# A change to a kernel

A Trainium2 kernel in raw Bass. Each change is traced through the code before it is run; then its result is given, and at the end why.

## The inputs

From the reference program:

~~~python
kernel_name = 'mk_conv_preact_d4_conv_nchw384_d9e6d1'
~~~

The reference program's inputs, by name, type and shape:

~~~text
x: float32 [8, 384, 32, 32]
L0_conv_w_qkv: float32 [1152, 384]
L0_conv_w_proj: float32 [384, 384]
L0_conv_b_proj: float32 [384]
L1_conv_ln1_g: float32 [384]
L1_conv_ln1_b: float32 [384]
L1_conv_Lambda: float32 [192, 2]
L1_conv_Bmat: float32 [192, 384, 2]
L1_conv_Cmat: float32 [384, 192, 2]
L1_conv_D: float32 [384]
L1_conv_log_step: float32 [192]
L1_conv_ln2_g: float32 [384]
L1_conv_ln2_b: float32 [384]
L1_conv_W_enc: float32 [768, 384]
L1_conv_W_dec: float32 [384, 384]
L2_conv_w77: float32 [384, 1, 7, 7]
L2_conv_b77: float32 [384]
L2_conv_w53: float32 [384, 1, 5, 3]
L2_conv_b53: float32 [384]
L2_conv_w35: float32 [384, 1, 3, 5]
L2_conv_b35: float32 [384]
L2_conv_w7w: float32 [384, 1, 1, 7]
L2_conv_w7h: float32 [384, 1, 7, 1]
L2_conv_w5w: float32 [384, 1, 1, 5]
L2_conv_w5h: float32 [384, 1, 5, 1]
L3_conv_Wk: float32 [384, 384]
L3_conv_Wv: float32 [384, 384]
L3_conv_Wr: float32 [384, 384]
L3_conv_Wo: float32 [384, 384]
L3_conv_ln_g: float32 [384]
L3_conv_ln_b: float32 [384]
L3_conv_w_param: float32 [384]
L3_conv_u: float32 [384]
L3_conv_conv_w: float32 [384, 384, 3, 3]
L3_conv_bn_g: float32 [384]
L3_conv_bn_b: float32 [384]
L3_conv_gamma_g: float32 [1, 384, 1, 1]
L3_conv_gamma_s: float32 [1, 384, 1, 1]
~~~

## The kernel

This version passes the check below. Parts that the changes do not touch are left out, as marked.

~~~python
from contextlib import ExitStack
import numpy as np
import concourse.bass as bass
from concourse import mybir
F32 = mybir.dt.float32
F32R = mybir.dt.float32r
ALU = mybir.AluOpType
ACT = mybir.ActivationFunctionType
AX = mybir.AxisListType
P = 128
HALF = 512
BANKS = 8
# ... lines 13 to 15 left out
    def __init__(self, sem, per=None, head=0):
        self.sem, self.per, self.head, self.count = sem, per, head, 0
    def next(self):
        self.count += 1
        return self.sem
# ... lines 21 to 23 left out
    def at(self, nth, i=None):
        assert self.per is None or nth <= self.per
        if i is None:
            return nth
        assert nth + self.head >= 1
        return i * self.per + nth + self.head
# ... lines 30 to 35 left out
def as_f32(ap):
    return ap.bitcast(F32)
def turn_weights(nc, name, ident, pieces, loads):
    with ExitStack() as ctx:
        turned_psum = ctx.enter_context(nc.psum_tensor(name + "_turning", [P, 4, HALF], F32))
        loaded = ctx.enter_context(nc.semaphore(name + "_loaded"))
        turned = Signal(ctx.enter_context(nc.semaphore(name + "_turned")))
        kept = [Signal(ctx.enter_context(nc.semaphore(f"{name}_kept{n}"))) for n in range(2)]
        block = ctx.enter_context(nc.Block())
        @block.sync
        def _(sp):
            for tile, source in loads:
                sp.dma_start(tile, source).then_inc(loaded, 16)
# ... lines 49 to 59 left out
        def keep(eng, copy, parity):
            for n, (blocks, target) in enumerate(pieces):
                if n % 2 == parity:
                    eng.wait_ge(turned.sem, turned.at(n + 1))
                    rows, cols = blocks[0].shape
                    source = turned_psum[0:cols, n % 4, 0:len(blocks) * rows]
                    if len(target.shape) == 3:
                        source = source.rearrange("p (a b) -> p a b", b=target.shape[2])
                    copy(target, source).then_inc(kept[parity].next(), 1)
        @block.scalar
        def _(act):
            act.wait_ge(loaded, 16 * len(loads))
            keep(act, nc.scalar.copy, 0)
# ... lines 73 to 78 stand in the diff
        block = ctx.enter_context(nc.Block())
        @block.gpsimd
        def _(pool):
# ... lines 82 to 94 left out
class GroupNorm:
    STEPS = 15
    def __init__(self, nc, sb, turn, name):
        self.nc, self.turn = nc, turn
        self.stats = sb(name + "_stats", [P, 6, 6], F32)
        self.both = sb(name + "_both", [P, 2], F32)
        self.moments = sb(name + "_moments", [P, 2], F32)
        self.var = sb(name + "_var", [P, 1], F32)
# ... lines 103 to 113 stand in the diff
        dve.wait_ge(step.sem, step.now(i))
        nc.vector.scalar_tensor_tensor(both[:, 1:2], both[:, 0:1], both[:, 0:1], both[:, 1:2],
                                                       ALU.mult, ALU.add).then_inc(ready.next(), 1)
# ... lines 117 to 134 left out
HEAD = 48
HEADS = 8
B, C, T = 8, 384, 1024
CT = C // P
def attention_layer(nc, const, x_in, x_out, w_qkv, w_proj, b_proj):
    SCALE = HEAD ** -0.5
    KEYS = T // P
    UNITS = 2 * KEYS
# ... lines 143 to 163 stand in the diff
                nc.sbuf_tensor("v_rows", [P, CT, C], F32) as v_rows, \
                nc.sbuf_tensor("proj_rows", [P, CT, HEADS, 64], F32) as proj_rows:
            with nc.semaphore("pad_zero") as pad_zero, nc.Block() as block:
                @block.vector
                def _(dve):
                    nc.vector.memset(proj_rows[:, :, :, :], 0.0).then_inc(pad_zero, 1)
                    nc.vector.memset(qk_rows[:, :, :], 0.0).then_inc(pad_zero, 1)
                    dve.wait_ge(pad_zero, 2)
            pieces, loads = [], [(v_rows[:, :, :], w_qkv[2 * C:3 * C].rearrange("(r p) c -> p r c", p=P)),
                                 (proj_b[:, :], b_proj.rearrange("(p t) -> p t", t=CT))]
            for which in range(2):
                for odd in range(2):
                    loads.append((qk_rows[64 * odd:64 * odd + HEAD, which * PAIRS:(which + 1) * PAIRS, :],
                                  w_qkv[which * C:(which + 1) * C].rearrange("(j s d) c -> s d j c", s=2, d=HEAD)[odd]))
# ... lines 178 to 228 stand in the diff
        max_turned = signal("max_turned", HEADS, 1)
# ... lines 230 to 242 stand in the diff
        y_made = signal("y_made", 2 * CT, 2 * CT)
        filled = signal("filled")
        turned_ident = signal("turned_ident")
        def slot(n):
            return m_psum[:, 2 * n:2 * n + 2, :].rearrange("p a b -> p (a b)")
        def nth(number, per_one, i):
            return (number - (i is not None)) * per_one
# ... lines 250 to 312 stand in the diff
                at = nth(pair, 1, i)
                act.wait_ge(qk_made.sem, qk_made.at(2 * at + part + 1, i))
# ... lines 315 to 325 stand in the diff
                if i is not None:
                    act.wait_ge(max_placed, (i * HEADS + g) * 16)
                nc.scalar.copy(max_row[MAX_ROW:MAX_ROW + 1, :], slot(0)[MAX_ROW:MAX_ROW + 1, :]).then_inc(max_copied.next(), 1)
# ... lines 329 to 337 stand in the diff
                    nc.scalar.copy(v[:, tile, :, 0:HEAD], m_psum[:, 2 * (tile % 2), 0:C].rearrange(
                        "p (h d) -> p h d", d=HEAD)).then_inc(v_kept.next(), 1)
            def group_rstd(i):
# ... lines 341 to 349 left out
            with act.Fori(0, B) as i:
                for h in range(HEADS):
                    for n in range(UNITS):
# ... lines 353 to 360 left out
                            copy_max(h + 1, i)
                        if n == 1 and h > 0:
# ... lines 363 to 374 stand in the diff
            dve.sem_inc(*pair_done.lead())
# ... lines 376 to 384 stand in the diff
            def normalise(t, i):
# ... lines 386 to 393 stand in the diff
            def split(pair, part, i):
                at = nth(pair, 1, i)
                for odd in range(2):
                    s = (2 * pair + odd) % SLOTS
                    dve.wait_ge(qk_high.sem, qk_high.at(4 * at + 2 * part + odd + 1, i))
                    rows = HEAD if part == 0 else 64
                    source = slot(part)[64 * odd:64 * odd + rows, :]
# ... lines 401 to 410 left out
            def low_values(tile, i):
                dve.wait_ge(v_kept.sem, v_kept.at(tile + 1, i))
                source = m_psum[:, 2 * (tile % 2), 0:C].rearrange("p (h d) -> p h d", d=HEAD)
                nc.vector.tensor_tensor(v[:, tile, :, 64:64 + HEAD], source, as_f32(v[:, tile, :, 0:HEAD]),
# ... lines 415 to 435 stand in the diff
                row_max(0, tile, None)
            for tile in range(KEYS):
                low_values(tile, None)
# ... lines 439 to 463 stand in the diff
                                                    ALU.subtract).then_inc(vector_low.next(), 1)
                add_low(HEADS - 1, 0, i)
# ... lines 466 to 482 stand in the diff
            pe.sem_inc(*weighed.lead())
            pe.wait_ge(filled.sem, filled.at(ALL_FILLED))
            pe.wait_ge(turned_ident.sem, turned_ident.at(1))
            def groups(i):
                pe.wait_ge(gn_moments.sem, gn_moments.at(1, i))
                gn.tensor_groups(pe, m_psum[:, 2, 0:2], const["group_mean"]).then_inc(gn_groups.next(), 1)
            def values(i):
# ... lines 490 to 511 stand in the diff
                    ins = nc.tensor.matmul(m_psum[:, 2 * (tile % 2) + half, :],
                                           q_all[:, g % SLOTS, tile * P:(tile + 1) * P],
# ... lines 514 to 532 left out
            def weigh(u, i):
                h, n = u // UNITS, u % UNITS
                tile, half = n // 2, n % 2
                if n < 2:
                    pe.wait_ge(o_added.sem, o_added.at(2 * (h - 1) + n + 1, i))
# ... lines 538 to 556 stand in the diff
            project_qk(0, 1, None)
            for tile in range(KEYS):
# ... lines 559 to 564 left out
            with pe.Fori(0, B) as i:
                for u in range(N):
                    h, n = u // UNITS, u % UNITS
# ... lines 568 to 577 stand in the diff
                    if n == TURN_AT:
                        turn_max(h + 1, i)
                    if h % 2 == 0 and n == K_AT:
                        pe.wait_ge(max_copied.sem, max_copied.at(h + 1, i))
# ... lines 582 to 594 stand in the diff
                weigh(N - 1, i)
# ... lines 596 to 616 stand in the diff
        self.nc, self.mean_psum, self.var_psum, self.col_mean = nc, mean_psum, var_psum, col_mean
        self.inv = inv
# ... lines 619 to 627 left out
        cols = x[:, :, half * HALF:(half + 1) * HALF]
        return self.nc.vector.tensor_tensor(cols, cols, self.over_tiles(self.mean_psum[:, half, :]), ALU.subtract)
    def scalar_square(self, squares, x, half):
        cols = slice(half * HALF, (half + 1) * HALF)
# ... lines 632 to 637 left out
        cols = x[:, :, half * HALF:(half + 1) * HALF]
        return self.nc.vector.tensor_tensor(cols, cols, self.over_tiles(self.inv[:, half, :]), ALU.mult)
def s5_layer(nc, const, x_in, x_out, moments_out, w):
    TILES, J = 4, 2
    STATES = w["log_step"].shape[0]
# ... lines 643 to 647 left out
    RING = 4
    with ExitStack() as ctx:
        def sb(name, shape, dt=F32):
            return ctx.enter_context(nc.sbuf_tensor(name, shape, dt))
        def signal(name, per=None, head=0):
            return Signal(ctx.enter_context(nc.semaphore(name)), per, head)
# ... lines 654 to 657 left out
        rows = {n: sb(n + "_c", [P, CT]) for n in ("ln1_g", "ln1_b", "ln2_g", "ln2_b", "D")}
# ... lines 659 to 661 left out
        gn = GroupNorm(nc, sb, const["turn"], "gn1")
        xin = sb("xin1", [P, CT * T])
        xres = sb("xres1", [P, CT, T])
# ... lines 665 to 672 left out
        psum = ctx.enter_context(nc.psum_tensor("psum1", [P, RING, HALF], F32))
# ... lines 674 to 676 left out
        x_loaded, res_loaded, stored = (ctx.enter_context(nc.semaphore(n)) for n in ("x_loaded1", "res_loaded1", "stored1"))
# ... lines 678 to 687 left out
        count, times, high, low, whole = u[:, 0, :].bitcast(mybir.dt.int32), u[:, 1, :], u[:, 2, :], u[:, 3, :], z[:, 0, :]
# ... lines 689 to 695 left out
        with nc.cleanup_on_exit(), ExitStack() as setup:
            lam_loaded, b_loaded, c_loaded, w_loaded, params = (nc.alloc_semaphore(n) for n in (
                "lam_loaded", "b_loaded", "c_loaded", "w_loaded", "params"))
            counted, v, s, mixed, bar, turned, kept = (Signal(nc.alloc_semaphore(n)) for n in (
# ... lines 700 to 723 left out
            def _(pool):
                pool.iota(count, pattern=[[1, T]], base=0, channel_multiplier=0).then_inc(counted.next(), 1)
                pool.wait_ge(c_loaded, 16)
                for k in range(2):
                    for part in range(2):
                        source = c_rows[:, :, 2 * P + (part + k) % 2:2 * STATES:2]
                        pool.tensor_copy(c_mix[:, :, k, part * REST:(part + 1) * REST], source).then_inc(mixed.next(), 1)
# ... lines 731 to 846 left out
                        ins = nc.tensor.transpose(psum[:, n % RING, m * P:(m + 1) * P], source, const["ident"])
                    ins.then_inc(turned.next(), 1)
        xin_free = signal("xin_free1")
        step = signal("step1")
        act_step = signal("act_step1")
        gn_moments, gn_groups, gn_var, gn_rstd, gn_shift = (signal(n + "1", 1) for n in (
            "gn_moments", "gn_groups", "gn_var", "gn_rstd", "gn_shift"))
# ... lines 854 to 892 left out
        block = ctx.enter_context(nc.Block())
# ... lines 894 to 1200 left out
    S = 32
# ... lines 1202 to 1207 left out
        def sb(name, shape, dt=F32):
            return ctx.enter_context(nc.sbuf_tensor(name, shape, dt))
        def signal(name, per=None, head=0):
            return Signal(ctx.enter_context(nc.semaphore(name)), per, head)
        moments = sb("moments2", [P, B, 2])
        var, rstd, shift = (sb(n + "2", [P, B]) for n in ("var", "rstd", "shift"))
# ... lines 1214 to 1230 left out
            def _(sp):
                sp.wait_ge(tap_made.sem, tap_made.at(1))
                sp.dma_start(padded_dram.rearrange("t p a b -> p t (a b)"),
                             padded[:, :, :, :].rearrange("p t a b -> p t (a b)")).then_inc(tap_written, 16)
                sp.wait_ge(tap_written, 16)
# ... lines 1236 to 1248 left out
            def _(pool):
                pool.memset(bands[:, :, :, :, :], 0.0)
            @block.tensor
            def _(pe):
                nc.tensor.matmul(psum[:, 0, 0, 0:2 * B], const["group_mean"],
                                                   both[:, :, :].rearrange("p b e -> p (b e)"), start=True, stop=True).then_inc(grouped.next(), 1)
# ... lines 1255 to 1289 left out
        xn = sb("xn2", [P, 2, T])
# ... lines 1291 to 1293 left out
        x_loaded, stored = (ctx.enter_context(nc.semaphore(n)) for n in ("x_loaded2", "stored2"))
        band_loaded = [ctx.enter_context(nc.semaphore(f"band_loaded{n}")) for n in range(2)]
        normed = signal("normed", B, B)
        turned = signal("turned", B, B)
        PAIRS = GROUP // 2
# ... lines 1299 to 1302 left out
        def slot(ap, t):
            if isinstance(t, int):
                return ap[:, t % 2]
            names = "b c d e"[:2 * len(ap.shape) - 5]
            return ap[:, bass.ds(t % 2, 1)].rearrange(f"p a {names} -> p (a b) {names[2:]}")
        block = ctx.enter_context(nc.Block())
# ... lines 1309 to 1338 left out
            def normalise(b, t):
                if b == 0:
                    act.wait_ge(x_loaded, 16 if t is None else t * 16 + 32)
                if b >= 2:
                    act.wait_ge(turned.sem, turned.at(b - 1, t))
                source = slot(xb, 0 if t is None else t + 1)
                nc.scalar.activation(xn[:, b % 2, :], source[:, b, :], ACT.Identity,
                                     scale=rstd[:, b:b + 1], bias=shift[:, b:b + 1]).then_inc(normed.next(), 1)
# ... lines 1347 to 1403 left out
    S, CAP, LN_EPS, NEG = 32, 40.0, 1e-5, -1e38
    SLOTS, BANK = 3, 6
    with ExitStack() as ctx:
        def sb(name, shape, dt=F32):
            return ctx.enter_context(nc.sbuf_tensor(name, shape, dt))
        def signal(name, per=None, head=0):
            return Signal(ctx.enter_context(nc.semaphore(name)), per, head)
# ... lines 1411 to 1413 left out
        cols = {n: sb(n + "_3", [P, CT]) for n in names}
# ... lines 1415 to 1439 left out
            def _(dve):
                g0, g1, g2, minus = conv_w[:, :, :, 0, :], conv_w[:, :, :, 1, :], conv_w[:, :, :, 3, :], conv_w[:, :, :, 2, :]
                nc.vector.tensor_tensor(minus, g0, g2, ALU.add).then_inc(prepared, 1)
                dve.wait_ge(prepared, 1)
                nc.vector.tensor_tensor(minus, minus, g1, ALU.subtract).then_inc(prepared, 1)
                dve.wait_ge(prepared, 2)
                nc.vector.scalar_tensor_tensor(g1, minus, 0.5, g1, ALU.mult, ALU.add).then_inc(prepared, 1)
                dve.wait_ge(prepared, 3)
                nc.vector.tensor_scalar(minus, minus, 0.5, None, ALU.mult)
        with nc.Block() as block:
            @block.scalar
            def _(act):
                nc.scalar.activation(fade[:, :], cols["w_param"][:, :], ACT.Exp).then_inc(prepared, 1)
            @block.vector
            def _(dve):
                nc.vector.memset(eps[:, :], LN_EPS)
                nc.vector.memset(top[:, :], CAP)
                nc.vector.tensor_scalar(cap[:, :], cols["u"][:, :], -1.0, CAP, ALU.mult, ALU.add)
                nc.vector.tensor_scalar(bn_scale[:, :], cols["bn_g"][:, :], 1.0 / np.sqrt(1.0 + 1e-5), None, ALU.mult)
                nc.vector.tensor_scalar(bn_minus[:, :], cols["bn_g"][:, :], -1.0 / np.sqrt(1.0 + 1e-5), None, ALU.mult)
                dve.wait_ge(prepared, 4)
                nc.vector.tensor_scalar(decay[:, :], fade[:, :], -1.0, None, ALU.mult)
        gn = GroupNorm(nc, sb, const["turn"], "gn3")
        xin = sb("xin3", [P, CT * T])
        xres = sb("xres3", [P, CT, T])
# ... lines 1465 to 1483 left out
        RING = run("kv", 0, 6) + run("conv", 0, 1) + run("kv", 6, 10) + run("conv", 1, 2) + run("kv", 10, 12) + run("conv", 2, 7) + \
# ... lines 1485 to 1490 left out
        x_loaded, res_loaded, stored = (ctx.enter_context(nc.semaphore(n)) for n in ("x_loaded3", "res_loaded3", "stored3"))
        xin_free = signal("xin_free3")
        framed = signal("framed")
        step = signal("step3", 10 + CT, 10)
        act_step = signal("act_step3", 1 + 2 + ITEMS, 1)
        gn_moments, gn_groups, gn_var, gn_rstd, gn_shift, xp_made = (signal(n + "3", 1, 1) for n in (
            "gn_moments", "gn_groups", "gn_var", "gn_rstd", "gn_shift", "xp_made"))
# ... lines 1498 to 1542 left out
        block = ctx.enter_context(nc.Block())
# ... lines 1544 to 1557 left out
        def _(pool):
            pool.memset(xp[:, :, :, :], 0.0).then_inc(framed.next(), 1)
            for tile, value in ((num[:, :], 0.0), (den[:, :], 0.0), (to_f[:, 0, :], NEG), (to_f[:, 1, :], NEG), (to_f[:, 2, :], NEG)):
                pool.memset(tile[:, 0:1], value).then_inc(framed.next(), 1)
                pool.memset(tile[:, T + 1:T + 2], value).then_inc(framed.next(), 1)
# ... lines 1563 to 1911 left out
        const = {name: tile[:, :] for name, tile in tiles.items()}
# ... lines 1913 to 1938 left out
~~~

## The check

Each version is built for the chip and then run in the instruction-level simulator with its race detector on. The run must end, and the outputs must be finite and agree with the reference within bounds. A version can fail by a data race, a semaphore race, a deadlock, NaN or inf, wrong values, a read of memory that it has not written, or a refusal by the build. The simulator fills memory that was never written with NaN and refuses most reads of bytes that still belong to an earlier tile. The race detector takes semaphore waits and drains, with what follows from them, as order. Queue order serves between TensorE's matmuls and transposes, except in the row-tile case below; on another engine it does not order a compute instruction's write after an earlier compute instruction's read, whatever the distance. It also counts as data races, when nothing orders them, two engines on one PSUM bank and 32-partition quadrant, reads included; two matmuls from different row tiles of one tiling mode into one bank and quadrant; and two Pool instructions in which different Q7 cores both read or both write the same 16 partitions, the cores being counted from each operand's start partition. A wait on an engine's compute instruction covers its earlier compute instructions. Most reads of SBUF or PSUM bytes last written under another tensor's name are refused, padding included.

## Change 1, to the kernel above

~~~diff
--- before.py
+++ after.py
@@ -73,6 +73,46 @@
         @block.vector
         def _(dve):
             keep(dve, nc.vector.tensor_copy, 1)
+def split_weights(nc, name, ident, pieces, loads):
+    with ExitStack() as ctx:
+        turned_psum = ctx.enter_context(nc.psum_tensor(name + "_turning", [P, 4, HALF], F32))
+        loaded = ctx.enter_context(nc.semaphore(name + "_loaded"))
+        turned, high_kept, low_kept = (Signal(ctx.enter_context(nc.semaphore(f"{name}_{n}"))) for n in ("turned", "high", "low"))
+        block = ctx.enter_context(nc.Block())
+        def source_of(n):
+            blocks = pieces[n][0]
+            rows, cols = blocks[0].shape
+            return turned_psum[0:cols, n % 4, 0:len(blocks) * rows]
+        split = [n for n, (_, targets) in enumerate(pieces) if len(targets) == 2]
+        @block.sync
+        def _(sp):
+            for tile, source in loads:
+                sp.dma_start(tile, source).then_inc(loaded, 16)
+        @block.tensor
+        def _(pe):
+            pe.wait_ge(loaded, 16 * len(loads))
+            for n, (blocks, _) in enumerate(pieces):
+                if n >= 4:
+                    pe.wait_ge(high_kept.sem, high_kept.at(n - 3))
+                    if n - 4 in split:
+                        pe.wait_ge(low_kept.sem, low_kept.at(split.index(n - 4) + 1))
+                for j, source in enumerate(blocks):
+                    rows, cols = source.shape
+                    ins = nc.tensor.transpose(turned_psum[0:cols, n % 4, j * rows:(j + 1) * rows], source,
+                                              ident[0:rows, 0:rows])
+                ins.then_inc(turned.next(), 1)
+        @block.scalar
+        def _(act):
+            act.wait_ge(loaded, 16 * len(loads))
+            for n, (_, targets) in enumerate(pieces):
+                act.wait_ge(turned.sem, turned.at(n + 1))
+                nc.scalar.copy(targets[0], source_of(n)).then_inc(high_kept.next(), 1)
+        @block.vector
+        def _(dve):
+            for n in split:
+                dve.wait_ge(high_kept.sem, high_kept.at(n + 1))
+                high, low = pieces[n][1]
+                nc.vector.tensor_tensor(low, source_of(n), as_f32(high), ALU.subtract).then_inc(low_kept.next(), 1)
 def make_constants(nc, ident, group_mean, col_mean):
     with ExitStack() as ctx:
         filled = Signal(ctx.enter_context(nc.semaphore("filled")))
@@ -103,11 +143,15 @@
         self.log = sb(name + "_log", [P, 1], F32)
         self.rstd = sb(name + "_rstd", [P, 1], F32)
         self.shift = sb(name + "_shift", [P, 1], F32)
+    def vector_stats(self, x, first, last, step):
+        for n in range(first, last):
+            self.nc.vector.bn_stats(self.stats[:, n, :], x[:, n * HALF:(n + 1) * HALF]).then_inc(step.next(), 1)
     def vector_moments(self, dve, x, step, i, ready):
+        chunks = x.shape[1] // HALF
+        self.vector_stats(x, 0, chunks, step)
+        self.vector_total(dve, chunks, step, i, ready)
+    def vector_total(self, dve, chunks, step, i, ready):
         nc, both = self.nc, self.both
-        chunks = x.shape[1] // HALF
-        for n in range(chunks):
-            nc.vector.bn_stats(self.stats[:, n, :], x[:, n * HALF:(n + 1) * HALF]).then_inc(step.next(), 1)
         dve.wait_ge(step.sem, step.now(i))
         dve.sem_inc(self.turn, 1)
         nc.vector.bn_aggr(both[:, :], self.stats[:, 0:chunks, :].rearrange("p a b -> p (a b)")).then_inc(step.next(), 1)
@@ -143,21 +187,21 @@
     N = HEADS * UNITS
     RING, SLOTS, LAG = 4, 4, 2
     PAIRS = HEADS // 2
-    ALL_FILLED = 10
+    ALL_FILLED = 5
     ROW_UNITS = (2, 3, 4, 5, 6, 7, 8, 9)
     ROWS_AT, TURN_AT, K_AT, Q_AT = ROW_UNITS[0], 11, 12, 14
-    GN_AT = HEADS - 3
-    VECTOR_LOWS = (0, 12, 14)
-    POOL_LOWS = [n for n in range(UNITS) if n not in VECTOR_LOWS]
+    GN_AT = HEADS - 5
+    USED = 2 * HEAD + 16
+    VECTOR_LOWS = [(h, n) for h in range(HEADS) for n in (0, 12, 14) if h > 0 or n > 0]
+    POOL_LOWS = [(h, n) for h in range(HEADS) for n in range(UNITS) if (h, n) not in VECTOR_LOWS]
     ADD_AT, INV_AT, SPREAD_AT = 1, 6, 0
     with ExitStack() as ctx:
         def sb(name, shape, dt=F32):
             return ctx.enter_context(nc.sbuf_tensor(name, shape, dt))
         def signal(name, per=None, head=0):
             return Signal(ctx.enter_context(nc.semaphore(name)), per, head)
-        q_w = sb("q_w", [P, CT, PAIRS, P])
-        k_w = sb("k_w", [P, CT, PAIRS, P])
-        v_w = sb("v_w", [P, CT, C])
+        weights = {name: [sb(f"{name}_w_{part}", [P, CT, cols], F32R) for part in ("hi", "lo")]
+                   for name, cols in (("q", PAIRS * P), ("k", PAIRS * P), ("v", C))}
         proj_w = sb("proj_w", [P, PAIRS, C])
         proj_b = sb("proj_b", [P, CT])
         with nc.sbuf_tensor("qk_rows", [P, 2 * PAIRS, C], F32) as qk_rows, \
@@ -178,51 +222,51 @@
             for m in range(CT):
                 loads.append((proj_rows[:, m, :, 0:HEAD], w_proj.rearrange("(p m) (h d) -> m p h d", m=CT, d=HEAD)[m]))
             for t in range(CT):
-                for w, first in ((q_w, 0), (k_w, PAIRS)):
-                    pieces.append(([qk_rows[:, first + j, t::CT] for j in range(PAIRS)],
-                                   w[:, t, :, :].rearrange("p a b -> p (a b)")))
-                pieces.append(([v_rows[:, r, t::CT] for r in range(CT)], v_w[:, t, :]))
+                for name, first in (("q", 0), ("k", PAIRS)):
+                    pieces.append(([qk_rows[:, first + j, t::CT] for j in range(PAIRS)], [w[:, t, :] for w in weights[name]]))
+                pieces.append(([v_rows[:, r, t::CT] for r in range(CT)], [w[:, t, :] for w in weights["v"]]))
             for pair in range(PAIRS):
                 pieces.append(([proj_rows[:, m, 2 * pair:2 * pair + 2, :].rearrange("p a b -> p (a b)")
-                                for m in range(CT)], proj_w[:, pair, :]))
-            turn_weights(nc, "w0", const["ident"], pieces, loads)
+                                for m in range(CT)], [proj_w[:, pair, :]]))
+            split_weights(nc, "w0", const["ident"], pieces, loads)
         gn = GroupNorm(nc, sb, const["turn"], "gn0")
         xin = sb("xin", [P, CT * T])
-        xres = sb("xres", [P, CT * T])
-        xn = sb("xn", [P, CT, T])
+        xn_hi = sb("xn_hi", [P, CT, T], F32R)
+        xn_lo = sb("xn_lo", [P, CT, T], F32R)
         q_all = sb("q_all", [P, SLOTS, T], F32R)
         k_hi = sb("k_hi", [P, SLOTS, T], F32R)
         k_lo = sb("k_lo", [P, SLOTS, T], F32R)
-        v = sb("v", [P, KEYS, HEADS, P], F32R)
+        v = sb("v", [P, KEYS, HEADS, USED], F32R)
         MAX_ROW = 96
         maxima = sb("maxima", [P, MAX_ROW + KEYS], F32R)
         max_row = sb("max_row", [P, T], F32R)
         probs = sb("probs", [P, RING, HALF])
         probs_hi = sb("probs_hi", [P, RING, HALF], F32R)
         probs_lo = sb("probs_lo", [P, RING, HALF], F32R)
-        o_raw = sb("o_raw", [P, 2, T])
+        heads = sb("heads", [P, PAIRS, T])
         sums_cols = sb("sums_cols", [P, KEYS])
         inv_cols = sb("inv_cols", [P, KEYS])
-        inv_rows = sb("inv_rows", [P, T])
-        spread = sb("spread", [P, P])
-        heads_out = sb("heads_out", [P, PAIRS, T])
+        inv_wide = sb("inv_wide", [P, T])
+        inv_row = nc.dram_tensor("inv_row", [2, T], F32).ap()
         ident_r = sb("ident_r", [P, P], F32R)
         s_psum = ctx.enter_context(nc.psum_tensor("s_psum", [P, 2, HALF], F32))
         o_psum = ctx.enter_context(nc.psum_tensor("o_psum", [P, 2, HALF], F32))
         m_psum = ctx.enter_context(nc.psum_tensor("m_psum", [P, 4, HALF], F32))
         x_loaded, res_loaded, stored, max_placed = (ctx.enter_context(nc.semaphore(n)) for n in
                                                     ("x_loaded", "res_loaded", "stored", "max_placed"))
-        sums_moved, inv_moved = (ctx.enter_context(nc.semaphore(n)) for n in ("sums_moved", "inv_moved"))
+        sums_moved, inv_moved, inv_wide_made, k_again = (ctx.enter_context(nc.semaphore(n)) for n in (
+            "sums_moved", "inv_moved", "inv_wide_made", "k_again"))
         xin_free = signal("xin_free")
         step = signal("step", 10, 10)
         act_step = signal("act_step", 1, 1)
         gn_moments, gn_groups, gn_var, gn_rstd = (signal(n, 1, 1) for n in ("gn_moments", "gn_groups", "gn_var", "gn_rstd"))
+        xn_whole = signal("xn_whole", CT, CT)
+        xn_high = signal("xn_high", CT, CT)
         xn_ready = signal("xn_ready", CT, CT)
         v_made = signal("v_made", KEYS, KEYS)
         v_kept = signal("v_kept", KEYS, KEYS)
         qk_made = signal("qk_made", 2 * PAIRS, 2)
         qk_high = signal("qk_high", 4 * PAIRS, 4)
-        k_again = signal("k_again", 2 * PAIRS, 2)
         qk_low = signal("qk_low", 4 * PAIRS, 4)
         rows_made = signal("rows_made", KEYS * HEADS, KEYS)
         rows_max = signal("rows_max", KEYS * HEADS, KEYS)
@@ -230,13 +274,12 @@
         max_copied = signal("max_copied", HEADS, 1)
         scored = signal("scored", N, LAG)
         exped = signal("exped", N)
-        vector_low = signal("vector_low", HEADS * len(VECTOR_LOWS))
-        pool_low = signal("pool_low", HEADS * len(POOL_LOWS))
+        vector_low = signal("vector_low", len(VECTOR_LOWS))
+        pool_low = signal("pool_low", len(POOL_LOWS))
         weighed = signal("weighed", N, RING)
         o_copied = signal("o_copied", 2 * HEADS)
         o_added = signal("o_added", 2 * HEADS, 2)
         inverted = signal("inverted", HEADS)
-        inv_spread = signal("inv_spread", PAIRS)
         pair_done = signal("pair_done", PAIRS, 2)
         v_low = signal("v_low", KEYS, KEYS)
         projected = signal("projected", 2 * CT)
@@ -250,63 +293,70 @@
         block = ctx.enter_context(nc.Block())
         @block.sync
         def _(sp):
-            sp.sem_inc(stored, 16)
             def place_max(g, i):
                 sp.wait_ge(max_copied.sem, max_copied.at(nth(g, 1, i) + 1, i))
                 sp.dma_start(as_f32(q_all[HEAD:HEAD + 1, g % SLOTS, :]), as_f32(max_row[MAX_ROW:MAX_ROW + 1, :])).then_inc(max_placed, 16)
+            def repeat_k(pair, i):
+                sp.wait_ge(qk_high.sem, qk_high.at(4 * nth(pair, 1, i) + 2, i))
+                for odd in range(2):
+                    s = (2 * pair + odd) % SLOTS
+                    sp.dma_start(as_f32(k_hi[64:128, s, :]), as_f32(k_hi[0:64, s, :])).then_inc(k_again, 16)
             def move_sums(h, i):
                 row = 64 * (h % 2)
                 sp.wait_ge(o_added.sem, o_added.at(2 * h + 2, i))
-                sp.dma_start(sums_cols[:, :], o_raw[row + HEAD:row + HEAD + 1, h // 2 % 2, :].rearrange("a (p j) -> a p j", j=KEYS)).then_inc(sums_moved, 16)
+                sp.dma_start(sums_cols[:, :], heads[row + HEAD:row + HEAD + 1, h // 2, :].rearrange("a (p j) -> a p j", j=KEYS)).then_inc(sums_moved, 16)
                 sp.wait_ge(inverted.sem, inverted.at(h + 1, i))
-                sp.dma_start(inv_rows[row:row + 1, :].rearrange("a (p j) -> a p j", j=KEYS), inv_cols[:, :]).then_inc(inv_moved, 16)
+                sp.dma_start(inv_row[h % 2:h % 2 + 1].rearrange("a (p j) -> (a p) j", j=KEYS), inv_cols[:, :]).then_inc(inv_moved, 16)
+            def widen(h, i):
+                row = 64 * (h % 2)
+                sp.wait_ge(inv_moved, i * (16 * HEADS) + 16 * (h + 1))
+                sp.dma_start(inv_wide[row:row + HEAD, :], inv_row[h % 2:h % 2 + 1].broadcast_to([HEAD, T])).then_inc(inv_wide_made, 16)
+            sp.dma_start(xin[:, :], x_in[0:1].rearrange("a (p t) n -> p (a t n)", t=CT)).then_inc(x_loaded, 16)
+            repeat_k(0, None)
             place_max(0, None)
+            sp.wait_ge(xin_free.sem, 1)
+            sp.dma_start(xin[:, :], x_in[1 % B:1 % B + 1].rearrange("a (p t) n -> p (a t n)", t=CT)).then_inc(x_loaded, 16)
             with sp.Fori(0, B) as i:
-                sp.wait_ge(stored, i * 16 + 16)
-                sp.dma_start(xres[:, :], x_in[bass.ds(i, 1)].rearrange("a (p t) n -> p (a t n)", t=CT)).then_inc(res_loaded, 16)
                 for h in range(HEADS):
                     if h > 0:
                         move_sums(h - 1, i)
+                        widen(h - 1, i)
+                    if h == HEADS - 1:
+                        sp.wait_ge(xin_free.sem, i + 2)
+                        sp.dma_start(xin[:, :], x_in[bass.ds(i, 1)].rearrange("a (p t) n -> p (a t n)", t=CT)).then_inc(res_loaded, 16)
                     place_max(h + 1, i)
+                    if h % 2 == 0:
+                        repeat_k(h // 2 + 1, i)
                 move_sums(HEADS - 1, i)
+                widen(HEADS - 1, i)
                 sp.wait_ge(y_made.sem, y_made.at(2 * CT, i))
-                sp.dma_start(x_out[bass.ds(i, 1)].rearrange("a (p t) n -> p (a t n)", t=CT), xres[:, :]).then_inc(stored, 16)
-            sp.wait_ge(stored, 16 * B + 16)
+                sp.dma_start(x_out[bass.ds(i, 1)].rearrange("a (p t) n -> p (a t n)", t=CT), xin[:, :]).then_inc(stored, 16)
+                sp.wait_ge(stored, i * 16 + 16)
+                sp.dma_start(xin[:, :], x_in[bass.ds((i + 2) % B, 1)].rearrange("a (p t) n -> p (a t n)", t=CT)).then_inc(x_loaded, 16)
+            sp.wait_ge(x_loaded, 16 * (B + 2))
             sp.wait_ge(max_placed, 16 * (HEADS * B + 1))
+            sp.wait_ge(k_again, 32 * (PAIRS * B + 1))
             sp.wait_ge(sums_moved, 16 * HEADS * B)
             sp.wait_ge(inv_moved, 16 * HEADS * B)
+            sp.wait_ge(inv_wide_made, 16 * HEADS * B)
         @block.gpsimd
         def _(pool):
-            pool.dma_start(xin[:, :], x_in[0:1].rearrange("a (p t) n -> p (a t n)", t=CT)).then_inc(x_loaded, 16)
             pool.memset(as_f32(k_lo[:, :, :]), 0.0).then_inc(filled.next(), 1)
             pool.memset(as_f32(maxima[:, :]), 0.0).then_inc(filled.next(), 1)
-            pool.memset(as_f32(v[:, :, :, :]), 0.0).then_inc(filled.next(), 1)
-            pool.memset(spread[:, :], 0.0).then_inc(filled.next(), 1)
-            pool.memset(inv_rows[:, :], 0.0).then_inc(filled.next(), 1)
-            pool.memset(heads_out[:, :, :], 0.0).then_inc(filled.next(), 1)
-            pool.wait_ge(filled.sem, filled.at(6))
-            pool.memset(spread[0:1, 0:64], 1.0).then_inc(filled.next(), 1)
-            pool.memset(spread[64:65, 64:P], 1.0).then_inc(filled.next(), 1)
-            pool.wait_ge(filled.sem, filled.at(8))
+            pool.memset(inv_wide[:, :], 0.0).then_inc(filled.next(), 1)
             pool.memset(as_f32(v[:, :, :, HEAD:64]), 1.0).then_inc(filled.next(), 1)
-            pool.wait_ge(filled.sem, filled.at(9))
+            pool.wait_ge(filled.sem, filled.at(4))
             pool.memset(as_f32(k_lo[32:64, :, :]), 1.0).then_inc(filled.next(), 1)
-            pool.wait_ge(xin_free.sem, 1)
-            pool.dma_start(xin[:, :], x_in[1 % B:1 % B + 1].rearrange("a (p t) n -> p (a t n)", t=CT)).then_inc(x_loaded, 16)
             with pool.Fori(0, B) as i:
                 for h in range(HEADS):
                     for n in range(UNITS):
                         u = h * UNITS + n
-                        if n in POOL_LOWS:
+                        if (h, n) in POOL_LOWS:
                             pool.wait_ge(exped.sem, exped.at(u + 1, i))
                             pool.tensor_tensor(probs_lo[:, u % RING, :], probs[:, u % RING, :], as_f32(probs_hi[:, u % RING, :]),
                                                ALU.subtract).then_inc(pool_low.next(), 1)
-                        if h == GN_AT + 1 and n == ROWS_AT + 1:
-                            pool.wait_ge(xin_free.sem, i + 2)
-                            pool.dma_start(xin[:, :], x_in[bass.ds((i + 2) % B, 1)].rearrange("a (p t) n -> p (a t n)", t=CT)).then_inc(x_loaded, 16)
             assert filled.count == ALL_FILLED
             pool_low.end_of_pass()
-            pool.wait_ge(x_loaded, 16 * (B + 2))
         @block.scalar
         def _(act):
             def split(pair, part, i):
@@ -315,11 +365,6 @@
                 for odd in range(2):
                     target = (k_hi, q_all)[part][0:64, (2 * pair + odd) % SLOTS, :]
                     nc.scalar.copy(target, slot(part)[64 * odd:64 * odd + 64, :]).then_inc(qk_high.next(), 1)
-                if part == 0:
-                    act.wait_ge(qk_high.sem, qk_high.at(4 * at + 2, i))
-                    for odd in range(2):
-                        s = (2 * pair + odd) % SLOTS
-                        nc.scalar.copy(k_hi[64:128, s, :], as_f32(k_hi[0:64, s, :])).then_inc(k_again.next(), 1)
             def copy_max(g, i):
                 at = nth(g, 1, i)
                 act.wait_ge(max_turned.sem, max_turned.at(at + 1, i))
@@ -329,9 +374,9 @@
             def copy_out(h, half, i):
                 row = 64 * (h % 2)
                 act.wait_ge(weighed.sem, weighed.at((h + 1) * UNITS - 1 + half, i))
-                if half == 0 and h % 2 == 0:
-                    act.wait_ge(pair_done.sem, pair_done.at(h // 2 - 1, i))
-                nc.scalar.copy(o_raw[row:row + 64, h // 2 % 2, half * HALF:(half + 1) * HALF], o_psum[0:64, half, :]).then_inc(o_copied.next(), 1)
+                if half == 0 and h == 0:
+                    act.wait_ge(y_made.sem, y_made.at(0, i))
+                nc.scalar.copy(heads[row:row + 64, h // 2, half * HALF:(half + 1) * HALF], o_psum[0:64, half, :]).then_inc(o_copied.next(), 1)
             def keep_values(i):
                 for tile in range(KEYS):
                     act.wait_ge(v_made.sem, v_made.at(tile + 1, i))
@@ -363,12 +408,12 @@
                             copy_out(h - 1, 1, i)
                         if n == 0 and h > 0:
                             copy_out(h - 1, 0, i)
-                        if h == GN_AT and n == UNITS - 3:
+                        if h == GN_AT + 1 and n == UNITS - 3:
                             group_rstd(i)
                 copy_out(HEADS - 1, 0, i)
                 copy_out(HEADS - 1, 1, i)
                 keep_values(i)
-            for s in (act_step, gn_rstd, v_kept, qk_high, k_again, max_copied, exped, o_copied):
+            for s in (act_step, gn_rstd, v_kept, qk_high, max_copied, exped, o_copied):
                 s.end_of_pass()
         @block.vector
         def _(dve):
@@ -376,9 +421,12 @@
             dve.sem_inc(*o_added.lead())
             dve.sem_inc(*y_made.lead())
             dve.wait_ge(filled.sem, filled.at(ALL_FILLED))
+            def measure(first, last, i):
+                if first == 0:
+                    dve.wait_ge(x_loaded, 16 if i is None else i * 16 + 32)
+                gn.vector_stats(xin[:, :], first, last, step)
             def moments(i):
-                dve.wait_ge(x_loaded, 16 if i is None else i * 16 + 32)
-                gn.vector_moments(dve, xin[:, :], step, i, gn_moments)
+                gn.vector_total(dve, 2 * CT, step, i, gn_moments)
             def variance(i):
                 dve.wait_ge(gn_groups.sem, gn_groups.at(1, i))
                 gn.vector_variance(dve, m_psum[:, 2, 0:2], step, i, gn_var)
@@ -386,8 +434,14 @@
                 if t == 0:
                     dve.wait_ge(gn_rstd.sem, gn_rstd.at(1, i))
                     gn.vector_shift(dve, step, i)
-                nc.vector.tensor_scalar(xn[:, t, :], xin[:, t * T:(t + 1) * T], gn.rstd[:, :], gn.shift[:, :],
-                                        ALU.mult, ALU.add).then_inc(xn_ready.next(), 1)
+                at = xin[:, t * T:(t + 1) * T]
+                nc.vector.tensor_scalar(at, at, gn.rstd[:, :], gn.shift[:, :], ALU.mult, ALU.add).then_inc(xn_whole.next(), 1)
+            def split_high(t, i):
+                dve.wait_ge(xn_whole.sem, xn_whole.at(t + 1, i))
+                nc.vector.tensor_copy(xn_hi[:, t, :], xin[:, t * T:(t + 1) * T]).then_inc(xn_high.next(), 1)
+            def split_low(t, i):
+                dve.wait_ge(xn_high.sem, xn_high.at(t + 1, i))
+                nc.vector.tensor_tensor(xn_lo[:, t, :], xin[:, t * T:(t + 1) * T], as_f32(xn_hi[:, t, :]), ALU.subtract).then_inc(xn_ready.next(), 1)
                 if t == CT - 1:
                     dve.wait_ge(xn_ready.sem, xn_ready.at(CT, i))
                     dve.sem_inc(xin_free.sem, 1)
@@ -415,21 +469,26 @@
                                         ALU.subtract).then_inc(v_low.next(), 1)
             def add_low(h, half, i):
                 row = 64 * (h % 2)
-                at = o_raw[row:row + 64, h // 2 % 2, half * HALF:(half + 1) * HALF]
+                at = heads[row:row + HEAD, h // 2, half * HALF:(half + 1) * HALF]
                 dve.wait_ge(o_copied.sem, o_copied.at(2 * h + half + 1, i))
-                nc.vector.tensor_tensor(at, o_psum[64:128, half, :], at, ALU.add).then_inc(o_added.next(), 1)
+                nc.vector.tensor_tensor(at, o_psum[64:64 + HEAD, half, :], at, ALU.add).then_inc(o_added.next(), 1)
             def invert(h, i):
                 dve.wait_ge(sums_moved, i * (16 * HEADS) + (h + 1) * 16)
                 if h > 0:
                     dve.wait_ge(inv_moved, i * (16 * HEADS) + h * 16)
                 nc.vector.reciprocal(inv_cols[:, :], sums_cols[:, :]).then_inc(inverted.next(), 1)
-            def divide(pair, at, i):
-                dve.wait_ge(inv_spread.sem, inv_spread.at(pair + 1, i))
-                nc.vector.tensor_tensor(heads_out[:, pair, :], o_raw[:, pair % 2, :], slot(at), ALU.mult).then_inc(pair_done.next(), 1)
+            def divide(pair, i):
+                dve.wait_ge(inv_wide_made, i * (16 * HEADS) + 16 * (2 * pair + 2))
+                nc.vector.tensor_tensor(heads[:, pair, :], heads[:, pair, :], inv_wide[:, :], ALU.mult).then_inc(pair_done.next(), 1)
+            measure(0, 2 * CT, None)
             moments(None)
             variance(None)
             for t in range(CT):
                 normalise(t, None)
+            for t in range(CT):
+                split_high(t, None)
+            for t in range(CT):
+                split_low(t, None)
             split(0, 0, None)
             split(0, 1, None)
             for tile in range(KEYS):
@@ -439,25 +498,29 @@
             with dve.Fori(0, B) as i:
                 for h in range(HEADS):
                     for n in range(UNITS):
-                        if h == GN_AT and n == 0:
+                        if h == GN_AT and n >= 10:
+                            measure(n - 10, n - 9, i)
+                        if h == GN_AT + 1 and n == 1:
                             moments(i)
-                        if h == GN_AT and n == UNITS - 4:
+                        if h == GN_AT + 1 and n == UNITS - 4:
                             variance(i)
-                        if h == GN_AT and n in (UNITS - 2, UNITS - 1):
-                            normalise(n - UNITS + 2, i)
-                        if h == GN_AT + 1 and n == ROWS_AT - 1:
-                            normalise(2, i)
+                        if (h, n) in ((GN_AT + 2, 0), (GN_AT + 2, 1), (GN_AT + 2, 6)):
+                            normalise((0, 1, 6).index(n), i)
+                        if (h, n) in ((GN_AT + 2, 10), (GN_AT + 2, 13), (GN_AT + 3, 1)):
+                            split_high((10, 13, 1).index(n), i)
+                        if (h, n) in ((GN_AT + 2, 11), (GN_AT + 2, 15), (GN_AT + 3, 10)):
+                            split_low((11, 15, 10).index(n), i)
                         if h % 2 == 0 and n in (K_AT + 1, Q_AT + 1):
                             split(h // 2 + 1, int(n == Q_AT + 1), i)
                         if h > 1 and h % 2 and n == SPREAD_AT + 1:
-                            divide(h // 2 - 1, 0, i)
+                            divide(h // 2 - 1, i)
                         if h > 0 and n in (ADD_AT, ADD_AT + 1):
                             add_low(h - 1, n - ADD_AT, i)
                         if n in ROW_UNITS:
                             row_max(h + 1, ROW_UNITS.index(n), i)
                         if h > 0 and n == INV_AT:
                             invert(h - 1, i)
-                        if n in VECTOR_LOWS:
+                        if (h, n) in VECTOR_LOWS:
                             u = h * UNITS + n
                             dve.wait_ge(exped.sem, exped.at(u + 1, i))
                             nc.vector.tensor_tensor(probs_lo[:, u % RING, :], probs[:, u % RING, :], as_f32(probs_hi[:, u % RING, :]),
@@ -466,17 +529,17 @@
                 add_low(HEADS - 1, 1, i)
                 for tile in range(KEYS):
                     low_values(tile, i)
-                    if tile == KEYS // 2:
+                    if tile == 2:
                         invert(HEADS - 1, i)
-                divide(PAIRS - 1, 1, i)
+                divide(PAIRS - 1, i)
                 dve.wait_ge(res_loaded, i * 16 + 16)
                 for n in range(2 * CT):
                     m, half = n // 2, n % 2
                     dve.wait_ge(projected.sem, projected.at(n + 1, i))
                     cols = slice(m * T + half * HALF, m * T + (half + 1) * HALF)
-                    nc.vector.scalar_tensor_tensor(xres[:, cols], m_psum[:, n % 4, :], proj_b[:, m:m + 1], xres[:, cols],
+                    nc.vector.scalar_tensor_tensor(xin[:, cols], m_psum[:, n % 4, :], proj_b[:, m:m + 1], xin[:, cols],
                                                    ALU.add, ALU.add).then_inc(y_made.next(), 1)
-            for s in (step, gn_moments, gn_var, xn_ready, qk_low, rows_max, vector_low, o_added, v_low, inverted, pair_done, y_made):
+            for s in (step, gn_moments, gn_var, xn_whole, xn_high, xn_ready, qk_low, rows_max, vector_low, o_added, v_low, inverted, pair_done, y_made):
                 s.end_of_pass()
         @block.tensor
         def _(pe):
@@ -490,22 +553,28 @@
                 for tile in range(KEYS):
                     if tile >= 2:
                         pe.wait_ge(v_low.sem, v_low.at(tile - 1, i))
+                    k = 0
                     for t in range(CT):
-                        ins = nc.tensor.matmul(m_psum[:, 2 * (tile % 2), 0:C], xn[:, t, tile * P:(tile + 1) * P],
-                                               v_w[:, t, :], start=(t == 0), stop=(t == CT - 1))
+                        for x, w in ((xn_hi, weights["v"][0]), (xn_hi, weights["v"][1]), (xn_lo, weights["v"][0])):
+                            ins = nc.tensor.matmul(m_psum[:, 2 * (tile % 2), 0:C], x[:, t, tile * P:(tile + 1) * P],
+                                                   w[:, t, :], start=(k == 0), stop=(k == 3 * CT - 1))
+                            k += 1
                     ins.then_inc(v_made.next(), 1)
             def project_qk(pair, part, i):
-                w = (k_w, q_w)[part]
+                high, low = weights[("k", "q")[part]]
                 for half in range(2):
+                    k = 0
                     for t in range(CT):
-                        ins = nc.tensor.matmul(m_psum[:, 2 * part + half, :], w[:, t, pair % PAIRS, :],
-                                               xn[:, t, half * HALF:(half + 1) * HALF], start=(t == 0), stop=(t == CT - 1))
+                        for w, x in ((high, xn_hi), (high, xn_lo), (low, xn_hi)):
+                            ins = nc.tensor.matmul(m_psum[:, 2 * part + half, :], w[:, t, pair % PAIRS * P:(pair % PAIRS + 1) * P],
+                                                   x[:, t, half * HALF:(half + 1) * HALF], start=(k == 0), stop=(k == 3 * CT - 1))
+                            k += 1
                 ins.then_inc(qk_made.next(), 1)
             def row_scores(g, tile, i):
                 if tile == 0:
                     pair = nth(g // 2, 1, i)
                     pe.wait_ge(qk_low.sem, qk_low.at(4 * pair + 4, i))
-                    pe.wait_ge(k_again.sem, k_again.at(2 * pair + 2, i))
+                    pe.wait_ge(k_again, 32 * (g // 2 + 1) + (0 if i is None else i * (32 * PAIRS)))
                 if tile >= 2:
                     pe.wait_ge(rows_max.sem, rows_max.at(nth(g, KEYS, i) + tile - 1, i))
                 for half in range(2):
@@ -538,19 +607,13 @@
                 if u == 0:
                     pe.wait_ge(v_low.sem, v_low.at(0, i))
                 pe.wait_ge(exped.sem, exped.at(u + 1, i))
-                nc.tensor.matmul(o_psum[:, half, :], v[:, tile, h, :], probs_hi[:, u % RING, :], start=(tile == 0), stop=False)
-                if n in VECTOR_LOWS:
-                    pe.wait_ge(vector_low.sem, vector_low.at(h * len(VECTOR_LOWS) + VECTOR_LOWS.index(n) + 1, i))
+                nc.tensor.matmul(o_psum[0:USED, half, :], v[:, tile, h, :], probs_hi[:, u % RING, :], start=(tile == 0), stop=False)
+                if (h, n) in VECTOR_LOWS:
+                    pe.wait_ge(vector_low.sem, vector_low.at(VECTOR_LOWS.index((h, n)) + 1, i))
                 else:
-                    pe.wait_ge(pool_low.sem, pool_low.at(h * len(POOL_LOWS) + POOL_LOWS.index(n) + 1, i))
-                nc.tensor.matmul(o_psum[:, half, :], v[:, tile, h, :], probs_lo[:, u % RING, :], start=False,
+                    pe.wait_ge(pool_low.sem, pool_low.at(POOL_LOWS.index((h, n)) + 1, i))
+                nc.tensor.matmul(o_psum[0:USED, half, :], v[:, tile, h, :], probs_lo[:, u % RING, :], start=False,
                                  stop=(tile == KEYS - 1)).then_inc(weighed.next(), 1)
-            def spread_inverses(pair, at, i):
-                pe.wait_ge(inv_moved, i * (16 * HEADS) + 16 * (2 * pair + 2))
-                for half in range(2):
-                    ins = nc.tensor.matmul(m_psum[:, 2 * at + half, :], spread[:, :], inv_rows[:, half * HALF:(half + 1) * HALF],
-                                           start=True, stop=True)
-                ins.then_inc(inv_spread.next(), 1)
             groups(None)
             pe.wait_ge(xn_ready.sem, xn_ready.at(CT))
             project_qk(0, 0, None)
@@ -568,10 +631,6 @@
                     if n in ROW_UNITS:
                         if n == ROWS_AT and h == 0:
                             pe.wait_ge(y_made.sem, y_made.at(0, i))
-                        if n == ROWS_AT and h == GN_AT + 1:
-                            pe.wait_ge(gn_var.sem, gn_var.at(1, i))
-                        if n == ROWS_AT and h % 2:
-                            pe.wait_ge(pair_done.sem, pair_done.at(h // 2, i))
                         if n == ROWS_AT and h % 2 == 0:
                             pe.wait_ge(max_copied.sem, max_copied.at(h, i))
                         row_scores(h + 1, ROW_UNITS.index(n), i)
@@ -582,13 +641,12 @@
                         if h == HEADS - 2:
                             pe.wait_ge(xn_ready.sem, xn_ready.at(CT, i))
                         project_qk(h // 2 + 1, 0, i)
+                    if h == GN_AT + 1 and n == Q_AT:
+                        pe.wait_ge(gn_var.sem, gn_var.at(1, i))
                     if h % 2 == 0 and n == Q_AT:
                         project_qk(h // 2 + 1, 1, i)
-                    if h == GN_AT and n == UNITS - 5:
+                    if h == GN_AT + 1 and n == UNITS - 5:
                         groups(i)
-                    if h > 1 and h % 2 and n == SPREAD_AT:
-                        pe.wait_ge(qk_low.sem, qk_low.at(4 * (h // 2) + 2, i))
-                        spread_inverses(h // 2 - 1, 0, i)
                     scores(u + LAG, i)
                     if u > 0:
                         weigh(u - 1, i)
@@ -596,21 +654,24 @@
                 pe.wait_ge(max_copied.sem, max_copied.at(HEADS, i))
                 values(i)
                 pe.wait_ge(v_low.sem, v_low.at(KEYS, i))
-                spread_inverses(PAIRS - 1, 1, i)
-                for n in range(2 * CT):
+                def project_out(n, first, last):
                     m, half = n // 2, n % 2
-                    if n == 2:
-                        pe.wait_ge(pair_done.sem, pair_done.at(PAIRS, i))
-                    if n >= 4:
-                        pe.wait_ge(y_made.sem, y_made.at(n - 3, i))
-                    for pair in range(PAIRS):
-                        if n == 0 and pair == PAIRS - 1:
-                            pe.wait_ge(pair_done.sem, pair_done.at(PAIRS, i))
+                    for pair in range(first, last):
                         ins = nc.tensor.matmul(m_psum[:, n % 4, :], proj_w[:, pair, m * P:(m + 1) * P],
-                                               heads_out[:, pair, half * HALF:(half + 1) * HALF],
+                                               heads[:, pair, half * HALF:(half + 1) * HALF],
                                                start=(pair == 0), stop=(pair == PAIRS - 1))
-                    ins.then_inc(projected.next(), 1)
-            for s in (gn_groups, v_made, qk_made, rows_made, max_turned, scored, weighed, inv_spread, projected):
+                    if last == PAIRS:
+                        ins.then_inc(projected.next(), 1)
+                pe.wait_ge(pair_done.sem, pair_done.at(PAIRS - 1, i))
+                for n in range(4):
+                    project_out(n, 0, PAIRS - 1)
+                pe.wait_ge(pair_done.sem, pair_done.at(PAIRS, i))
+                for n in range(4):
+                    project_out(n, PAIRS - 1, PAIRS)
+                for n in range(4, 2 * CT):
+                    pe.wait_ge(y_made.sem, y_made.at(n - 3, i))
+                    project_out(n, 0, PAIRS)
+            for s in (gn_groups, v_made, qk_made, rows_made, max_turned, scored, weighed, projected):
                 s.end_of_pass()
 class ChannelNorm:
     def __init__(self, nc, inv, mean_psum, var_psum, col_mean, eps):
~~~

### Trace

1. Hunks in order.
 - `split_weights`: 4-bank PSUM tile; semaphores loaded, turned, high, low.
 - GroupNorm moments split into `vector_stats` and `vector_total`.
 - Constants: `ALL_FILLED` 5, `GN_AT` 3, `USED` 112, lows listed as (h, n).
 - Buffers: hi/lo F32R weights, `xn_hi`/`xn_lo`, `v` 112 wide, `heads`, `inv_wide`, DRAM `inv_row`; `xres`, `o_raw`, `heads_out`, `spread` go.
 - Semaphores: `xn_whole`, `xn_high`, `inv_wide_made` come, `inv_spread` goes, `k_again` becomes a DMA count.
 - SP: `repeat_k`, `widen`, all x loads. Pool: five memsets, lows.
 - ACT: repeat copies go, `copy_out` into `heads`.
 - DVE: new schedule, y in place in `xin`.
 - PE: three-term products, M=112, no spread, `project_out` in two phases.

2. `split_weights`: 9 split pieces and 4 single ones. Can PE overwrite bank n%4 early? At n=4 it waits high 1 and low 1; at n=12, high 9 and low 9. DVE reads bank n%4 only after `high_kept.at(n + 1)`, so ACT has left it. Widths are 4·128=512 and 3·128=384, matching the targets. Closed.

3. Space per partition: weights 33792, proj_w 6144, proj_b 12, xin and xn 36864, q/k 49152, v 28672, maxima 416, max_row 4096, probs 24576, heads 16384, columns 64, inv_wide 4096, ident_r 512. The sum is 204780 B; the same list for the old version gives about 200684 B. Usable is about 212,800 B, so about 8,000 B remain for constants and GroupNorm's small tiles. The constants are in lines left out; nothing printed exceeds the limit. At setup, beside the constants, only the weights, proj and 23040 B of rows are live.

4. Fills. Memsets: k_lo, maxima, inv_wide, v ones make 4; `filled.at(4)`, then k_lo rows 32:64 make 5, equal to `ALL_FILLED`. Is any v column unwritten? 0:48 comes from ACT, 48:64 from the memset, 64:112 from `low_values`; 112 is `USED`. o_psum rows 112:128 are no longer written, and the reads are 0:64 and 64:112. Nothing unwritten is read.

5. `heads`: `copy_out` writes 64 rows, sums in 48:64; `add_low` adds 48 rows. `divide` multiplies all 128 rows. inv_wide rows 48:64 and 112:128 hold the memset zero, so pad rows become 0, finite, against zero rows of proj_w. Reuse: `copy_out(0,0)` waits `y_made.at(0, i)` = 6i+6, every earlier y, hence every earlier projection. The sums DMA reads before `divide` overwrites, since invert waits `sums_moved`.

6. `inv_wide` reuse: at h=3, n=1 DVE issues `divide(0)`, then `add_low(2,0)`; `add_low(2,1)` comes at n=2. SP's `widen(2)` follows `o_added.at(6)`, the latter, and a wait on a DVE instruction covers its earlier ones. `divide(0)` waits 32: exactly widen(0) and widen(1), with no third in flight. The last, `divide(3)`, waits 128(i+1).

7. `inv_row[0]`: `move_sums(2)` rewrites what widen(0) reads. It follows `inverted.at(3)`, made at h=3, n=6, after `divide(0)` had waited for both widens. Heads 4 and 6 repeat this at h=5 and 7, and head 0 of the next pass follows `divide(3)`. The write-to-read order is the `inv_moved` wait at 16(h+1), the full-count rule the Trainium skill gives for a DMA that reads another's output.

8. `repeat_k`: prologue `qk_high` 2; in the loop 4(pair−1)+2 plus head 4, the K copies of that pair. PE waits 32(g//2+1)+128i: g=0 gives 32, g=2 gives 64, g=8 gives 160+128i, matching two DMAs per pair. Could a later pair's increments fill the count? The next pair needs a `project_qk` that PE issues after this wait. Overwriting rows 64:128: head h−1 scores precede `project_qk` in PE, and `qk_high` follows `qk_made`. Ordered.

9. `xin`: loads x0, x1. In pass i, DVE waits 16i+32 at (3,10), takes six chunks n=10..15, totals at (4,1), keeping stats at 6. After `split_low(2)` at (6,10) it waits `xn_ready` and raises `xin_free` to i+2. SP then loads x[i] at h=7, DVE adds after `res_loaded` 16i+16, SP stores after all y_made, waits `stored` 16i+16, loads x[i+2]. The final count 16(B+2) agrees.

10. xn: normalise at (5,0),(5,1),(5,6); high at (5,10),(5,13),(6,1); low at (5,11),(5,15),(6,10). Each low follows its high, each high its normalise, with `xn_whole`/`xn_high` waits between. Does the high at (5,10) hit `project_qk(3,1)` of (4,14)? DVE's split at (4,15) waited `qk_high`, hence `qk_made`. PE's (6,12) waits `xn_ready`. Closed.

11. PSUM bank 2: `groups` writes it at (4,11), `variance` reads it at (4,12), and PE's Q projection at (4,14) first waits `gn_var.at(1, i)`; the K projection at 12 uses banks 0 and 1. `turn_max` is left out; it stands ahead of `groups` as before. ACT reaches `group_rstd` at (4,13) after DVE's variance: no cycle.

12. Removed `pair_done` wait before odd-h row scores: it protected `divide`'s PSUM read, which is gone. Banks 0 to 3 are covered there by `qk_low.at(4 * pair + 4)`. PE's wait on `qk_low` for the spread goes with the spread.

13. Lows: (0,0) moves to Pool, giving 23 vector and 105 pool entries. The lists are in issue order, so `.index` +1 is the right count, and each engine waits `exped` for the slot.

14. Output: after `v_low` KEYS and `pair_done` 3 (made at (7,1)), banks 0..3 take pairs 0..2, then `pair_done` 4 and pair 3 with stop. n=4 waits y 1, n=5 waits y 2. One group per bank. `divide(3)` does not depend on projections, and SP reaches move_sums(7) past place_max(8), so nothing waits in a circle.

15. Operands and accuracy: each F32R weight and xn tile is written through an F32R output, as v and q are. Dropping only lo·lo leaves an error near fp32 size. `add_low` has one PSUM input. DMA bitcasts into k_hi resemble the one into q_all.

16. No fault was found. The riskiest new access is `widen` rewriting `inv_wide` beside `divide`, closed by `sp.wait_ge(o_added.sem, o_added.at(2 * h + 2, i))`. What remains is the unseen total of constants and the builder's view of new patterns. The forecast is a pass.

Verdict before the run: it passes the check (chance of passing: 82 in 100).

### Result

The version passed the check. It also gave the right result on a Trainium2 chip.

## Why change 1 passed

A near version failed with a data race:

~~~text
RaceCondition: Serialization hazard (Pool instruction with Q7 core 2 writing SBUF partitions 32-47 then Pool instruction with Q7 core 0 writing SBUF partitions 32-47): the earlier instruction is Pool instruction #15 and engine Pool is only synchronized with Pool instructions through #12 when the current instruction issues; two Q7 cores both reading, or both writing, the same 16 SBUF partitions at the same time can corrupt data and hang the Pool engine (seen on trn2 hardware). Make the Pool engine wait for the earlier instruction's completion before it issues the current one.
Earlier instruction:
[cut]
~~~

From that version to this one (the hunks that bear on the fault; 4 others are left out):

~~~diff
--- before.py
+++ after.py
@@ -346,5 +346,5 @@
             pool.memset(inv_wide[:, :], 0.0).then_inc(filled.next(), 1)
             pool.memset(as_f32(v[:, :, :, HEAD:64]), 1.0).then_inc(filled.next(), 1)
-            pool.wait_ge(filled.sem, filled.at(1))
+            pool.wait_ge(filled.sem, filled.at(4))
             pool.memset(as_f32(k_lo[32:64, :, :]), 1.0).then_inc(filled.next(), 1)
             with pool.Fori(0, B) as i:
~~~

The change rebuilds Pool's start-up fills. The full-height memsets, `inv_wide` and `v[:, :, :, HEAD:64]` among them, start at partition 0, so core 2 writes partitions 32-47. `pool.memset(as_f32(k_lo[32:64, :, :]), 1.0)` starts at 32, so core 0 writes the same partitions. The deciding rule comes from the message: two Q7 cores writing the same 16 partitions at once is a hazard, and Pool must wait for the earlier instruction's completion. The skill page on GPSIMD adds that consecutive Pool instructions are no barrier between cores.

`pool.wait_ge(filled.sem, filled.at(4))` covers all four earlier memsets. The near version has `filled.at(1)`, which covers only the first memset, of `k_lo`. Its message says Pool is synchronized through #12 while the earlier writer is #15. Three instructions past the covered one is, by count, likely the `v` memset. Cores are compared by partition, so different tensors do not help. The kernel before the change had `filled.at(9)` at this place. The later norm-schedule hunks do not concern this race.

The trace in hindsight. The forecast was right. Step 4 names the deciding wait, `filled.at(4)`, but uses it only as a count and never asks which Q7 cores write partitions 32-47, so the real risk closes without its reason. Step 16 names `widen` beside `divide` as riskiest, and the near run points elsewhere. Recounted and correct: 204780 B and 200684 B in step 3, 23 and 105 lows in step 13, 160+128i in step 8, 128(i+1) in step 6. The pass settles what steps 3 and 16 left open, the unseen constants and the builder's view of the new patterns, and agrees with step 15 on operands and accuracy. Step 11 rested in part on the left-out `turn_max`.

To carry over. When Pool memsets are removed or renumbered ahead of one that starts at a nonzero partition, recount its wait so that it covers every earlier Pool write in which another Q7 core, counted from that operand's start, touches the same 16 partitions, whatever the tensor.
